# A change to a kernel

A Trainium2 kernel in raw Bass. Each change is traced through the code before it is run; then its result is given, and at the end why.

## The inputs

From the reference program:

~~~python
kernel_name = 'mk_decoder_preln_d2_seqx_r4_d5b6ad'
~~~

The reference program's inputs, by name, type and shape:

~~~text
x: float32 [4, 512, 256]
ctx_512: float32 [4, 1024, 128]
L0_attn_Wq: float32 [256, 256]
L0_attn_bq: float32 [256]
L0_attn_Wk: float32 [256, 256]
L0_attn_bk: float32 [256]
L0_attn_Wv: float32 [256, 256]
L0_attn_bv: float32 [256]
L0_xattn_Wk: float32 [256, 256]
L0_xattn_bk: float32 [256]
L0_xattn_Wq: float32 [256, 256]
L0_xattn_bq: float32 [256]
L0_xattn_Wv: float32 [256, 256]
L0_xattn_bv: float32 [256]
L0_xattn_Wck: float32 [128, 256]
L0_xattn_bck: float32 [256]
L0_xattn_Wcq: float32 [256, 256]
L0_xattn_bcq: float32 [256]
L0_xattn_Wcv: float32 [128, 256]
L0_xattn_bcv: float32 [256]
L0_xattn_Wp: float32 [256, 256]
L0_xattn_bp: float32 [256]
L0_ffn_weight: float32 [256, 256]
L0_ffn_bias: float32 [256]
L1_attn_W_qkv: float32 [256, 768]
L1_attn_b_qkv: float32 [768]
L1_attn_W_out: float32 [256, 256]
L1_attn_b_out: float32 [256]
L1_attn_w_sur: float32 [256]
L1_attn_b_sur: float32 []
L1_attn_threshold: float32 []
L1_xattn_ln1_g: float32 [256]
L1_xattn_ln1_b: float32 [256]
L1_xattn_ln2_g: float32 [256]
L1_xattn_ln2_b: float32 [256]
L1_xattn_a1_wq: float32 [16, 256, 32]
L1_xattn_a1_wk: float32 [16, 256, 32]
L1_xattn_a1_wv: float32 [16, 256, 32]
L1_xattn_a1_li1_w: float32 [512, 256]
L1_xattn_a1_li1_b: float32 [256]
L1_xattn_a1_lnx_g: float32 [256]
L1_xattn_a1_lnx_b: float32 [256]
L1_xattn_a1_lny_g: float32 [256]
L1_xattn_a1_lny_b: float32 [256]
L1_xattn_a1_ln3_g: float32 [256]
L1_xattn_a1_ln3_b: float32 [256]
L1_xattn_a1_li2_w: float32 [256, 1024]
L1_xattn_a1_li2_b: float32 [1024]
L1_xattn_a1_li3_w: float32 [1024, 256]
L1_xattn_a1_li3_b: float32 [256]
L1_xattn_a2_wq: float32 [16, 256, 32]
L1_xattn_a2_wk: float32 [16, 128, 32]
L1_xattn_a2_wv: float32 [16, 128, 32]
L1_xattn_a2_li1_w: float32 [512, 256]
L1_xattn_a2_li1_b: float32 [256]
L1_xattn_a2_lnx_g: float32 [256]
L1_xattn_a2_lnx_b: float32 [256]
L1_xattn_a2_lny_g: float32 [128]
L1_xattn_a2_lny_b: float32 [128]
L1_xattn_a2_ln3_g: float32 [256]
L1_xattn_a2_ln3_b: float32 [256]
L1_xattn_a2_li2_w: float32 [256, 1024]
L1_xattn_a2_li2_b: float32 [1024]
L1_xattn_a2_li3_w: float32 [1024, 256]
L1_xattn_a2_li3_b: float32 [256]
L1_ffn_Wg: float32 [256, 8]
L1_ffn_bg: float32 [8]
L1_ffn_W1: float32 [8, 256, 1024]
L1_ffn_b1: float32 [8, 1024]
L1_ffn_W2: float32 [8, 1024, 256]
L1_ffn_b2: float32 [8, 256]
~~~

## The kernel

This version passes the check below. Parts that the changes do not touch are left out, as marked.

~~~python
from contextlib import ExitStack, contextmanager
import concourse.bass as bass
from concourse import mybir
F32 = mybir.dt.float32
BF16 = mybir.dt.bfloat16
U32 = mybir.dt.uint32
ALU = mybir.AluOpType
ACT = mybir.ActivationFunctionType
AX = mybir.AxisListType
P = 128
B, T, C = 4, 512, 256
TC, CC = 1024, 128
QT, KT, CT = T // P, C // P, TC // P
H, J = 16, 4
HG, W = H // J, 32
D16 = C // H
BANK = 512
# ... lines 18 to 78 left out
def decoder_layers(nc, es, dram, x5, psum, ident, nhalf, b1c):
# ... lines 80 to 107 left out
    Ccol, at, column_of = {}, 0, {}
    for a in ("a1", "a2"):
        for n, k in (("lnx_g", 2), ("lnx_b", 2), ("lny_g", 2 if a == "a1" else 1),
                     ("lny_b", 2 if a == "a1" else 1), ("ln3_g", 2), ("ln3_b", 2), ("li2_b", 8)):
            Ccol[f"L1_xattn_{a}_{n}"] = cols[:, at:at + k]
            column_of[f"L1_xattn_{a}_{n}"] = (at, k)
            at += k
    n_cols = at
# ... lines 116 to 307 left out
    def keep_running(pe, times, bank, at=3 * P):
        for _ in range(times):
            pe.matmul(psum[:, bank, at:at + P], ident[:, :], ident[:, :], start=True, stop=True, skip_group_check=True)
    def norm(tag, src, dst=None, turns=(), gain=None, n=QT, width=C, also=None, first=None, more=(), idle=(0, 0)):
        kts = width // P
        passes = [(src, dst, gain)] + list(more)
        jobs, before, loading = first or ((), None, None)
        names = ("dc", "var_ready", "rstd_ready", "normed", "turned", "raw_turned", "summed", "made",
                 "prepared", "pc")
        with stage(nc, tag, *names) as (block, dc, var_ready, rstd_ready, normed, turned, raw_turned,
# ... lines 318 to 358 left out
            def bank(t, k):
                i = t * kts + k if kts == 1 else k * n + t
# ... lines 361 to 363 left out
            if turns or also is not None or jobs:
                @block.tensor
                def _(pe):
# ... lines 367 to 381 left out
                    for t in range(n):
                        pe.wait_ge(normed, n * (len(passes) - 1) + t + 1)
                        for k in range(kts):
# ... lines 385 to 388 left out
                def _(act):
                    if not turns:
                        return
                    banks = n * kts // 4
                    if also is not None:
                        act.wait_ge(raw_turned, 1)
                        act.copy(also.rearrange("p k (a n) -> p (k a) n", n=BANK), psum[:, 4:4 + banks, :])
                    act.wait_ge(turned, 1)
                    per = banks // kts
                    for target, g, b_ in turns:
                        tv = target.rearrange("p k (a n) -> p k a n", n=BANK)
                        for k in range(kts):
                            src_ = psum[:, k * per:(k + 1) * per, :]
                            if g is None:
                                act.copy(tv[:, k], src_)
                            else:
                                act.activation(tv[:, k], src_, ACT.Identity, bias=b_[:, k:k + 1],
                                               scale=g[:, k:k + 1])
    def products(tag, jobs, before=None, start_wait=None, storing=None):
        on = {"act": [j for j in jobs if j[0] == "act"], "dve": [j for j in jobs if j[0] == "dve"]}
        place = {}
        for i, j in enumerate(jobs):
            place[i] = (j[0], sum(1 for k in jobs[:i + 1] if k[0] == j[0]))
        with stage(nc, tag, "summed", "act_free", "dve_free", "prepared", "pc", "stored") as (
                block, summed, act_free, dve_free, prepared, pc, stored):
            free = {"act": act_free, "dve": dve_free}
            @block.tensor
            def _(pe):
                if start_wait is not None:
                    pe.wait_ge(*start_wait)
                for i, (_e, pairs, n, _f) in enumerate(jobs):
                    if i >= 8:
                        e, count = place[i - 8]
                        pe.wait_ge(free[e], count)
                    for k, (lhsT, rhs) in enumerate(pairs):
                        last = pe.matmul(psum[:, i % 8, 0:n], lhsT, rhs, start=(k == 0),
                                         stop=(k == len(pairs) - 1))
                    last.then_inc(summed, 1)
            def evacuate(eng, name):
                for i, (e, _p, n, f) in enumerate(jobs):
                    if e == name:
                        eng.wait_ge(summed, i + 1)
                        f(eng, psum[:, i % 8, 0:n]).then_inc(free[name], 1)
            @block.scalar
            def _(act):
                evacuate(act, "act")
            @block.vector
            def _(dve):
                if before is not None:
                    dve.wait_ge(prepared, 1)
                evacuate(dve, "dve")
            @block.gpsimd
            def _(pool):
                if before is not None:
                    before(pool, chained(pool, pc))
                    pool.sem_inc(prepared, 1)
            if storing is not None:
                @block.sync
                def _(sp):
                    for t in range(QT):
                        sp.wait_ge(dve_free, t + 1)
                        storing(sp, t).then_inc(stored, 16)
                    sp.wait_ge(stored, 16 * QT)
    ROWS = 96
    def into_rows(dst, resid, lhs, w, n=C):
        jobs = []
        for t in range(QT):
            pairs = [(lhs[:, k, t * P:(t + 1) * P], w[:, k, :]) for k in range(w.shape[1])]
            def f(eng, bank, t=t):
                return eng.tensor_tensor(dst[:, t, :], bank, resid[:, t, :], ALU.add)
            jobs.append(("dve", pairs, n, f))
        return jobs
    def add_rows(dst, *parts):
        def before(pool, then):
            for part in parts:
                for t in range(QT):
                    p_ = part[:, t, :] if len(part.shape) == 3 else part
                    ins = pool.tensor_tensor(dst[:, t, :], dst[:, t, :], p_, ALU.add)
                then(ins)
        return before
    q_terms = nc.dram_tensor("q_terms", [HG - 1, 2, P, T], BF16, kind="Internal").ap()
    k_terms = nc.dram_tensor("k_terms", [HG - 1, 2, P, TC], BF16, kind="Internal").ap()
    a2_terms = nc.dram_tensor("a2_terms", [HG - 1, 2, P, TC], BF16, kind="Internal").ap()
# ... lines 472 to 487 stand in the diff
        order = list(range(kts))[::-1] if anti else list(range(kts))
        steps = [(g, kt) for g in range(HG) for kt in order]
        units = [(t, j, h) for t in range(QT) for j in range(J) for h in range(halves)]
        NU, nm = len(units), QT * J
        def of_group(g):
            return [("q", g, 0)] + ([] if terms is not None else [("k", g, h) for h in range(halves)])
        def of_tiles(a, b):
            return [("v", t, 0) for t in range(a, b)]
        first = of_group(0)
        if terms is None:
            jobs = first + of_group(1) + of_tiles(0, kts // 4) + of_group(2) + of_tiles(kts // 4, kts // 2) + \
                of_group(3) + of_tiles(kts // 2, kts)
        else:
            jobs = first + of_group(1) + of_group(2) + of_group(3)
        per_group = len(first)
        stored_of_group = 64 if terms is None else 32
        BEHIND = 4
        quads = [(t, h) for t in range(QT) for h in range(halves)]
        events = [("quad", 0, u) for u in range(len(quads))]
        for g in range(1, HG):
            mine = [("one", g, u) for u in range(NU)]
            events += mine[:BEHIND] + [("turn", g - 1, 0)] + mine[BEHIND:]
        events.append(("turn", HG - 1, 0))
        banks_of, used, free_at = [], {}, []
        for i, (kind, g, u) in enumerate(events):
            if kind == "quad":
                b0 = 0 if terms is not None and u >= HG - 1 and u % 2 else 4
                banks_of.append(list(range(b0, b0 + 4)))
            else:
                banks_of.append([4 + i % 2])
            free_at.append(max([used.get(b, -1) for b in banks_of[i]]) + 1)
            for b in banks_of[i]:
                used[b] = i
        turn_at = [events.index(("turn", g, 0)) for g in range(HG)]
        last_at = [turn_at[g] - 1 - (BEHIND if g + 1 < HG else 0) for g in range(HG)]
        n_before = turn_at[0] + 1
        before = list(range(n_before))
        early, during = spread_events(turn_at, kts)
        in_a_quad, since, asked = 3 if terms is None else 2, 0, 0
        then_event = []
        for kind, _g, _h in jobs[len(first):]:
            since += (wq if kind == "q" else wk if kind == "k" else wv).shape[1]
            take = (asked == 0 or since >= in_a_quad) and asked < n_before
            then_event.append(take)
            if take:
                asked, since = asked + 1, 0
        pad = scr[:, 0:nm * W // 2].bitcast(BF16).rearrange("p (m w) -> p m w", w=W)
        at = nm * W // 2
        found, at = scr[:, at:at + 2 * nm], at + 2 * nm
        left1, left2 = scr[:, at:at + nm], scr[:, at + nm:at + 2 * nm]
        three = scr[:, at + 2 * nm:at + 2 * nm + 3 * nm // 2].bitcast(BF16).rearrange("p (i m) -> p i m", i=3)
        low = xo[:, 0:2, :].rearrange("p a n -> p (a n)").bitcast(BF16).rearrange("p (s n) -> p s n", s=2)
        size = 2 * T + 2 * n_keys
        Qh, Qm, Kh, Km = [], [], [], []
        for s in range(2):
            o = s * size
            Qh.append(parts2[:, o:o + T])
            Qm.append(parts2[:, o + T:o + 2 * T])
            Kh.append(parts2[:, o + 2 * T:o + 2 * T + n_keys])
            Km.append(parts2[:, o + 2 * T + n_keys:o + size])
        def whole(kind, g, h):
            return QTg[:, g, :] if kind == "q" else KTg[:, g, h * BANK:(h + 1) * BANK]
        def high(kind, g, h):
            return Qh[g % 2] if kind == "q" else Kh[g % 2][:, h * BANK:(h + 1) * BANK]
        def middle(kind, g, h):
            return Qm[g % 2] if kind == "q" else Km[g % 2][:, h * BANK:(h + 1) * BANK]
        def ring(i):
            return psum[:, banks_of[i][0], :]
        with stage(nc, tag, "projected", "taken", "split_by_pool", "stored", "placed_a", "placed_b", "measured", "freed",
                   "dc", "pads_zero", "split", "scored", "exped", "masked", "weighed", "lifted", "divided") as (
                block, projected, taken, split_by_pool, stored, placed_a, placed_b, measured, freed,
                dc, pads_zero, split, scored, exped, masked, weighed, lifted, divided):
            placed = (placed_a, placed_b)
            @block.sync
            def _(sp):
                def place_q(g):
                    for r, i in enumerate((0, 1, 0)):
                        sp.dma_start(MQ[W * r:W * r + W, g % 2, :, :],
                                     q_terms[g - 1, i].rearrange("(j p) n -> p j n", j=J)).then_inc(placed[g % 2], 16)
                def place_k(g, kept):
# ... lines 568 to 592 left out
            def _(pe):
# ... lines 594 to 607 left out
                def event(i):
                    kind, g, u = events[i]
                    if free_at[i]:
                        pe.wait_ge(freed, free_at[i])
                    if kind == "turn":
                        pe.wait_ge(split, g + 1)
                        for t in range(QT):
                            last = pe.transpose(ring(i).bitcast(BF16)[:, t * P:(t + 1) * P],
                                                pad[:, t * J:(t + 1) * J, :].rearrange("p j w -> p (j w)"), identb[:, :])
                        last.then_inc(measured, 1)
                        return
                    if kind == "quad":
                        t, h = quads[u]
                        b0 = banks_of[i][0]
                        pe.wait_ge(taken, 2 + h if terms is None else 1 if b0 else len(jobs))
                        for j in range(J):
                            r = W * j
                            last = pe.matmul(psum[:, b0 + j, :], QTg[r:r + W, g, t * P:(t + 1) * P],
                                             KTg[r:r + W, g, h * BANK:(h + 1) * BANK], start=True, stop=True)
                        last.then_inc(measured, 1)
                        return
                    t, j, h = units[u]
                    if u == 0:
                        pe.wait_ge(placed[g % 2], 96 * ((g + 1) // 2))
                    pe.matmul(ring(i), MQ[0:ROWS, g % 2, j, t * P:(t + 1) * P],
                              MK[0:ROWS, g % 2, j, h * BANK:(h + 1) * BANK], start=True, stop=True).then_inc(measured, 1)
                def score(n):
                    g, kt = steps[n]
                    if n:
                        pe.wait_ge(exped, 2 * n)
                    if kt == order[0]:
                        pe.wait_ge(freed, turn_at[g] + 1)
                    for j in range(J):
                        pe.matmul(psum[:, j, :], KTg[W * j:W * j + W, g, kt * P:(kt + 1) * P], QTg[W * j:W * j + W, g, :],
                                  start=True, stop=False)
                    for j in range(J):
                        last = pe.matmul(psum[:, j, :], ones_b[W * j:W * j + W, :], low[W * j:W * j + W, g % 2, :],
                                         start=False, stop=True)
                    last.then_inc(scored, 1)
                def weigh(n):
                    g, kt = steps[n]
                    first_, final = kt == order[0], kt == order[-1]
                    pe.wait_ge(exped, 2 * n + 2)
                    if anti:
                        pe.wait_ge(masked, 2 * n + 2)
                    if first_ and g:
                        pe.wait_ge(lifted, 2 * g)
                    for j in range(J):
                        lhsT = V[:, kt, g * P + W * j:g * P + W * j + W]
                        slot = (2 * n + j // 2) % 4
                        o = psum[W * j:W * j + W, 6, :]
                        if anti:
                            if kt:
                                pe.matmul(o[:, 0:kt * P], lhsT, prob[:, slot, j % 2, 0:kt * P],
                                          start=first_, stop=False, skip_group_check=True)
                            pe.matmul(o[:, kt * P:(kt + 1) * P], lhsT, pm[:, slot, j % 2, :],
                                      start=False, stop=final, skip_group_check=True)
                        else:
                            pe.matmul(o, lhsT, prob[:, slot, j % 2, :], start=first_, stop=final, skip_group_check=True)
                def add_up(n):
                    g, kt = steps[n]
                    for j in range(J):
                        last = pe.matmul(psum[W * j:W * j + W, 7, :], ones_f[:, :], prob[:, (2 * n + j // 2) % 4, j % 2, :],
                                         start=(kt == order[0]), stop=(kt == order[-1]), skip_group_check=True)
                    last.then_inc(weighed, 1)
                if wait is not None:
                    pe.wait_ge(*wait)
                for i in range(len(first)):
                    project(i)
                queue = list(before)
                for i in range(len(first), len(jobs)):
                    project(i)
                    if then_event[i - len(first)]:
                        event(queue.pop(0))
                for ev in queue:
                    event(ev)
                pe.wait_ge(taken, len(jobs))
                score(0)
                for ev in early:
                    event(ev)
# ... lines 688 to 698 stand in the diff
            def _(act):
                act.preload_act_table_set("natural_log_exp_and_others")
                for i, (kind, g, h) in enumerate(jobs):
                    act.wait_ge(projected, i + 1)
                    bank = psum[:, i % 4, :]
                    if kind == "v":
                        act.copy(V[:, g, :], bank).then_inc(taken, 1)
                        continue
                    if g == 0:
                        act.copy(whole(kind, g, h), bank).then_inc(taken, 1)
                        continue
                    if g >= 3 and kind == "q":
                        act.wait_ge(stored, stored_of_group * (g - 2))
                    act.copy(whole(kind, g, h), bank)
                    act.copy(high(kind, g, h), bank).then_inc(taken, 1)
                for n, (g, kt) in enumerate(steps):
                    for p in range(2):
                        i = 2 * n + p
                        act.wait_ge(scored, n + 1)
                        if n >= 2:
                            act.wait_ge(weighed, n - 1)
                        act.activation(prob[:, i % 4, :, :], psum[:, 2 * p:2 * p + 2, :], ACT.Exp, scale=scale).then_inc(exped, 1)
            @block.gpsimd
            def _(pool):
                pool.memset(pad[:, :, :], 0.0).then_inc(pads_zero, 1)
                for i, (kind, g, h) in enumerate(jobs):
                    if kind == "v" or g == 0:
                        continue
                    pool.wait_ge(taken, i + 1)
                    pool.tensor_tensor(middle(kind, g, h), whole(kind, g, h), high(kind, g, h),
                                       ALU.subtract).then_inc(split_by_pool, 1)
                if anti:
                    for n, (g, kt) in enumerate(steps):
                        for p in range(2):
                            i = 2 * n + p
                            pool.wait_ge(exped, i + 1)
                            if n >= 2:
                                pool.wait_ge(weighed, n - 1)
                            pool.affine_select(pm[:, i % 4, :, :], prob[:, i % 4, :, kt * P:(kt + 1) * P], [[0, 2], [-1, P]],
                                               ALU.is_gt, 0.0, base=0, channel_multiplier=1).then_inc(masked, 1)
            @block.vector
            def _(dve):
                then = chained(dve, dc)
                def event(i):
                    kind, g, u = events[i]
                    dve.wait_ge(measured, i + 1)
                    if kind == "turn":
                        if g >= 2:
                            dve.wait_ge(scored, (g - 1) * kts)
                        dve.tensor_copy(low[:, g % 2, :], ring(i).bitcast(BF16)[:, 0:T]).then_inc(freed, 1)
                        return
                    if kind == "quad":
                        t, h = quads[u]
                        c = h * nm + t * J
                        b0 = banks_of[i][0]
                        dve.tensor_reduce(found[:, c:c + J], psum[:, b0:b0 + 4, :], AX.X, ALU.max).then_inc(freed, 1)
                    else:
                        t, j, h = units[u]
                        c = h * nm + t * J + j
                        dve.tensor_reduce(found[:, c:c + 1], ring(i), AX.X, ALU.max).then_inc(freed, 1)
                    if i == last_at[g]:
                        split_maxima(g, i)
                def split_maxima(g, i):
                    m = found[:, 0:nm]
                    dve.wait_ge(freed, i + 1)
                    if halves == 2:
                        then(dve.tensor_tensor(m, m, found[:, nm:2 * nm], ALU.max))
                    then(dve.tensor_copy(three[:, 0, :], m))
                    then(dve.tensor_tensor(left1, m, three[:, 0, :], ALU.subtract))
                    then(dve.tensor_copy(three[:, 1, :], left1))
                    then(dve.tensor_tensor(left2, left1, three[:, 1, :], ALU.subtract))
                    then(dve.tensor_copy(three[:, 2, :], left2))
                    if g == 0:
                        dve.wait_ge(pads_zero, 1)
                    dve.tensor_scalar(pad[:, :, 0:3], three[:, :, :].rearrange("p i m -> p m i"), -1.0, None,
                                      ALU.mult).then_inc(split, 1)
# ... lines 775 to 781 stand in the diff
                        part = slice(s * P, (s + 1) * P)
                        if s == 0:
                            dve.wait_ge(lifted, 2 * g)
                        then(dve.reciprocal(rs[:, part], rs[:, part]))
                        if s == 3:
                            dve.tensor_tensor(yT[:, g - 1, :], ob[:, :], rs[:, :], ALU.mult).then_inc(divided, 1)
                    if s == kts - 1 and g + 1 < HG:
                        dve.wait_ge(weighed, n + 1)
                        if g:
                            dve.wait_ge(divided, g)
                        dve.tensor_copy(ob[:, :], psum[:, 6, :]).then_inc(lifted, 1)
                        dve.tensor_copy(rs[:, :], psum[:, 7, :]).then_inc(lifted, 1)
    def narrow_heads(tag, q, k, v, V, n_keys, QTg, KTg, MQ, MK, causal=False, add=None):
        (wq, bq, srcQ), (wk, bk, srcK), wv = q, k, v
        kts, halves, scale = n_keys // P, n_keys // BANK, D16 ** -0.5
        steps = [(g, kt) for g in range(HG) for kt in range(kts)]
        units = [(t, j, h) for t in range(QT) for j in range(J) for h in range(halves)]
        NU, nm = len(units), QT * J
        def of_group(g):
            return [("q", g, 0)] + [("k", g, h) for h in range(halves)]
        def of_tiles(a, b):
            return [("v", t, 0) for t in range(a, b)]
        first, twos = of_group(0), kts // 2
        jobs = first + of_group(1) + of_tiles(0, twos // 2) + of_group(2) + of_group(3) + of_tiles(twos // 2, twos)
        per_group = 1 + halves
        BEHIND = 4
        quads = [(t, h) for t in range(QT) for h in range(halves)]
        events = [("quad", 0, u) for u in range(len(quads))]
        for g in range(1, HG):
            mine = [("one", g, u) for u in range(NU)]
            events += mine[:BEHIND] + [("turn", g - 1, 0)] + mine[BEHIND:]
        events.append(("turn", HG - 1, 0))
        banks_of, used, free_at = [], {}, []
        for i, (kind, g, u) in enumerate(events):
            banks_of.append([4, 5, 6, 7] if kind == "quad" else [4 + i % 2])
            free_at.append(max([used.get(b, -1) for b in banks_of[i]]) + 1)
            for b in banks_of[i]:
                used[b] = i
        turn_at = [events.index(("turn", g, 0)) for g in range(HG)]
        last_at = [turn_at[g] - 1 - (BEHIND if g + 1 < HG else 0) for g in range(HG)]
        n_before = turn_at[0] + 1
        before = list(range(n_before))
        early, during = spread_events(turn_at, kts)
        in_a_quad, since, asked = 3, 0, 0
        then_event = []
        for kind, _g, _h in jobs[len(first):]:
            since += (wq if kind == "q" else wk if kind == "k" else wv).shape[1]
            take = (asked == 0 or since >= in_a_quad) and asked < n_before
            then_event.append(take)
            if take:
                asked, since = asked + 1, 0
        pad = sm.rearrange("p (m w) -> p m w", w=W)
        found = stats[:, :, :].rearrange("p a b -> p (a b)")[:, 0:2 * nm]
        size = 2 * T + 2 * n_keys
        Qh, Qm, Kh, Km = [], [], [], []
        for s in range(2):
            o = s * size
            Qh.append(parts2[:, o:o + T])
            Qm.append(parts2[:, o + T:o + 2 * T])
            Kh.append(parts2[:, o + 2 * T:o + 2 * T + n_keys])
            Km.append(parts2[:, o + 2 * T + n_keys:o + size])
        def whole(kind, g, h):
            return QTg[:, g, :] if kind == "q" else KTg[:, g, h * BANK:(h + 1) * BANK]
        def high(kind, g, h):
            return Qh[g % 2] if kind == "q" else Kh[g % 2][:, h * BANK:(h + 1) * BANK]
        def middle(kind, g, h):
            return Qm[g % 2] if kind == "q" else Km[g % 2][:, h * BANK:(h + 1) * BANK]
        def keys_of(t):
            return (t + 1) * P if causal else BANK
        def first_query(kt):
            return kt * P if causal else 0
        def ring(i):
            return psum[:, banks_of[i][0], :]
        with stage(nc, tag, "projected", "taken", "split_by_pool", "stored", "placed_a", "placed_b", "measured", "freed",
                   "dc", "pads_zero", "pads_one", "negated", "scored", "exped", "masked", "weighed", "lifted",
                   "gathered", "inverted", "spread_in", "divided") as (
                block, projected, taken, split_by_pool, stored, placed_a, placed_b, measured, freed,
                dc, pads_zero, pads_one, negated, scored, exped, masked, weighed, lifted,
                gathered, inverted, spread_in, divided):
            placed = (placed_a, placed_b)
# ... lines 862 to 879 left out
            def _(pe):
# ... lines 881 to 900 left out
                              start=True, stop=False, skip_group_check=True)
                def event(i):
                    kind, g, u = events[i]
                    if free_at[i]:
                        pe.wait_ge(freed, free_at[i])
                    if kind == "turn":
                        pe.wait_ge(negated, g + 1)
                        for t in range(QT):
                            last = pe.transpose(ring(i)[:, t * P:(t + 1) * P],
                                                pad[:, t * J:(t + 1) * J, :].rearrange("p j w -> p (j w)"), ident[:, :])
                        last.then_inc(measured, 1)
                        return
                    if kind == "quad":
                        t, h = quads[u]
                        n = keys_of(t)
                        pe.wait_ge(taken, 2 + h)
                        if causal:
                            for j in range(J):
                                hide_later_keys(psum[:, 4 + j, :], t)
                        for j in range(J):
                            r = W * j
                            last = pe.matmul(psum[:, 4 + j, 0:n], QTg[r:r + W, g, t * P:(t + 1) * P],
                                             KTg[r:r + W, g, h * BANK:h * BANK + n], start=not causal, stop=True,
                                             skip_group_check=True)
                        last.then_inc(measured, 1)
                        return
                    t, j, h = units[u]
                    n = keys_of(t)
                    if u == 0:
                        pe.wait_ge(placed[g % 2], 96 * ((g + 1) // 2))
                    if causal:
                        hide_later_keys(ring(i), t)
                    pe.matmul(ring(i)[:, 0:n], MQ[0:ROWS, g % 2, j, t * P:(t + 1) * P],
                              MK[0:ROWS, g % 2, j, h * BANK:h * BANK + n], start=not causal, stop=True,
                              skip_group_check=True).then_inc(measured, 1)
                def score(n):
                    g, kt = steps[n]
                    q0 = first_query(kt)
                    if n:
                        pe.wait_ge(exped, 2 * n)
                    if kt == 0:
                        pe.wait_ge(freed, turn_at[g] + 1)
                    for j in range(J):
                        last = pe.matmul(psum[:, j, q0:T], KTg[W * j:W * j + W, g, kt * P:(kt + 1) * P],
                                         QTg[W * j:W * j + W, g, q0:T], start=True, stop=True)
                    last.then_inc(scored, 1)
                def weigh(n):
                    g, kt = steps[n]
                    q0 = first_query(kt)
                    pe.wait_ge(exped, 2 * n + 2)
                    if causal:
                        pe.wait_ge(masked, 2 * n + 2)
                    if n == 0:
                        pe.wait_ge(pads_one, 1)
                    if kt == 0 and g >= 2:
                        pe.wait_ge(divided, g - 1)
                    for j in range(J):
                        last = pe.matmul(psum[W * j:W * j + W, 6 + g % 2, q0:T],
                                         V[:, kt, g * P + W * j:g * P + W * j + W],
                                         prob[:, (2 * n + j // 2) % 4, j % 2, q0:T],
                                         start=(kt == 0), stop=(kt == kts - 1), skip_group_check=True)
                    last.then_inc(weighed, 1)
                def gather(g):
                    pe.wait_ge(lifted, g + 1)
                    gather_sums(pe, g, gathered)
                for i in range(len(first)):
                    project(i)
                queue = list(before)
                for i in range(len(first), len(jobs)):
                    project(i)
                    if then_event[i - len(first)]:
                        event(queue.pop(0))
                for ev in queue:
                    event(ev)
                pe.wait_ge(taken, len(jobs))
                score(0)
                for ev in early:
                    event(ev)
                for n, (g, kt) in enumerate(steps):
                    if n + 1 < len(steps):
# ... lines 981 to 992 stand in the diff
            @block.scalar
            def _(act):
                act.preload_act_table_set("natural_log_exp_and_others")
                for i, (kind, g, h) in enumerate(jobs):
                    act.wait_ge(projected, i + 1)
                    bank = psum[:, i % 4, :]
                    if kind == "v":
                        for a in range(2):
                            last = act.copy(V[:, 2 * g + a, :].rearrange("p (h w) -> p h w", w=W)[:, :, 0:D16],
                                            bank[:, a * C:(a + 1) * C].rearrange("p (h w) -> p h w", w=D16))
                        last.then_inc(taken, 1)
                        continue
                    bias = (bq if kind == "q" else bk)[:, g:g + 1]
                    if g == 0:
                        act.activation(whole(kind, g, h), bank, ACT.Identity, bias=bias).then_inc(taken, 1)
                        continue
                    if g >= 3 and kind == "q":
                        act.wait_ge(stored, 64 * (g - 2))
                    act.activation(whole(kind, g, h), bank, ACT.Identity, bias=bias)
                    act.activation(high(kind, g, h), bank, ACT.Identity, bias=bias).then_inc(taken, 1)
                for n, (g, kt) in enumerate(steps):
                    q0 = first_query(kt)
                    for p in range(2):
                        i = 2 * n + p
                        act.wait_ge(scored, n + 1)
                        if n >= 2:
                            act.wait_ge(weighed, n - 1)
                        act.activation(prob[:, i % 4, :, q0:T], psum[:, 2 * p:2 * p + 2, q0:T], ACT.Exp,
                                       scale=scale).then_inc(exped, 1)
            @block.gpsimd
            def _(pool):
                pool.memset(pad[:, :, :], 0.0).then_inc(pads_zero, 1)
                for i, (kind, g, h) in enumerate(jobs):
                    if kind == "v" or g == 0:
                        continue
                    pool.wait_ge(taken, i + 1)
                    pool.tensor_tensor(middle(kind, g, h), whole(kind, g, h), high(kind, g, h),
                                       ALU.subtract).then_inc(split_by_pool, 1)
                if causal:
                    for n, (g, kt) in enumerate(steps):
                        for p in range(2):
                            i = 2 * n + p
                            pool.wait_ge(exped, i + 1)
                            d = prob[:, i % 4, :, kt * P:(kt + 1) * P]
                            pool.affine_select(d, d, [[0, 2], [1, P]], ALU.is_ge, 0.0, base=0,
                                               channel_multiplier=-1).then_inc(masked, 1)
            @block.vector
            def _(dve):
                then = chained(dve, dc)
                def event(i):
                    kind, g, u = events[i]
                    dve.wait_ge(measured, i + 1)
                    if kind == "turn":
                        dve.tensor_tensor(QTg[:, g, :], QTg[:, g, :], ring(i), ALU.add).then_inc(freed, 1)
                        return
                    if kind == "quad":
                        t, h = quads[u]
                        c = h * nm + t * J
                        dve.tensor_reduce(found[:, c:c + J], psum[:, 4:8, 0:keys_of(t)], AX.X, ALU.max).then_inc(freed, 1)
                    else:
                        t, j, h = units[u]
                        c = h * nm + t * J + j
                        dve.tensor_reduce(found[:, c:c + 1], ring(i)[:, 0:keys_of(t)], AX.X, ALU.max).then_inc(freed, 1)
                    if i == last_at[g]:
                        negate_maxima(g, i)
                def negate_maxima(g, i):
                    m = found[:, 0:nm]
                    dve.wait_ge(freed, i + 1)
                    if halves == 2:
                        then(dve.tensor_tensor(m, m, found[:, nm:2 * nm], ALU.max))
                    if g == 0:
                        dve.wait_ge(pads_zero, 1)
                    dve.tensor_scalar(pad[:, :, 0], m, -1.0, None, ALU.mult).then_inc(negated, 1)
                    dve.wait_ge(negated, g + 1)
                dve.memset(V[:, :, :].rearrange("p t (h w) -> p (t h) w", w=W)[:, :, D16:W], 1.0).then_inc(pads_one, 1)
# ... lines 1068 to 1080 stand in the diff
                        dve.tensor_copy(ob[:, :], psum[:, 6 + g % 2, :]).then_inc(lifted, 1)
                invert(dve, HG - 1, gathered, inverted)
                divide(dve, then, HG - 1, spread_in, divided, 0, add)
    def gather_sums(pe, g, gathered):
        for t in range(QT):
            last = pe.matmul(psum[:, 6 + g % 2, t * J:(t + 1) * J], ob[:, t * P:(t + 1) * P], pads_of[:, :],
                             start=True, stop=True, skip_group_check=True)
        last.then_inc(gathered, 1)
    def invert(dve, g, gathered, inverted):
        dve.wait_ge(gathered, g + 1)
        dve.reciprocal(inverse[:, :], psum[:, 6 + g % 2, 0:QT * J]).then_inc(inverted, 1)
        dve.wait_ge(inverted, 2 * g + 1)
        dve.tensor_copy(rs.rearrange("p (m w) -> p m w", w=W),
                        inverse[:, :].unsqueeze(2).to_broadcast([P, QT * J, W])).then_inc(inverted, 1)
    def spread_inverses(pe, g, inverted, spread_in):
        pe.wait_ge(inverted, 2 * g + 2)
        for t in range(QT):
            last = pe.matmul(psum[:, 6 + g % 2, t * P:(t + 1) * P], rs[:, t * P:(t + 1) * P], ident[:, :],
                             start=True, stop=True, skip_group_check=True)
        last.then_inc(spread_in, 1)
    def divide(dve, then, g, spread_in, divided, g0=0, add=None):
        bank = psum[:, 6 + g % 2, :]
        dve.wait_ge(spread_in, g + 1)
        if add is None:
            dve.tensor_tensor(yT[:, g0 + g, :], ob[:, :], bank, ALU.mult).then_inc(divided, 1)
        else:
            then(dve.tensor_tensor(ob[:, :], ob[:, :], bank, ALU.mult))
            dve.scalar_tensor_tensor(yT[:, g0 + g, :], ob[:, :], add[:, g0 + g:g0 + g + 1],
                                     yT[:, g0 + g, :], ALU.add, ALU.add).then_inc(divided, 1)
        dve.wait_ge(divided, g + 1)
    e = Shared()
    e.Ccol, e.R, e.ROWS, e.V, e.Vc, e.add_rows, e.amax = \
        Ccol, R, ROWS, V, Vc, add_rows, amax
    e.whole_heads, e.stack, e.colQK, e.nhalf, e.minus_one = whole_heads, stack, colQK, nhalf, minus_one
    e.keep_running = keep_running
    e.narrow_heads, e.avg, e.bA, e.bD, e.cT, e.cnT, e.colB = \
        narrow_heads, avg, bA, bD, cT, cnT, colB
    e.dram, e.hT, e.ident, e.into_rows, e.load_qkv = \
        dram, hT, ident, into_rows, load_qkv
    e.mlp_loaded, e.nc, e.norm, e.ob, e.gather_sums, e.invert, e.spread_inverses, e.divide, e.identb = \
        mlp_loaded, nc, norm, ob, gather_sums, invert, spread_inverses, divide, identb
    e.mv, e.eps_var, e.rstd = mv, eps_var, rstd
    e.rows_in, e.load_x, e.load_context, e.context, e.normed_context, e.scr = \
        rows_in, load_x, load_context, context, normed_context, scr
    e.load_kv, e.kv_loaded, e.a2_stored, e.a2_terms, e.a2_keys, e.a2_values = \
        load_kv, kv_loaded, a2_stored, a2_terms, a2_keys, a2_values
    e.parts2, e.prob, e.products, e.psum,  e.quantise, e.stats, e.hide_below = \
        parts2, prob, products, psum, quantise, stats, hide_below
    e.q_stack, e.rs, e.rscale, e.scal, e.scale, e.slot_loaded, e.sm, e.small = \
        q_stack, rs, rscale, scal, scale, slot_loaded, sm, small
    e.vbig, e.w1k, e.w1q, e.w1v, e.w2k = \
        vbig, w1k, w1q, w1v, w2k
    e.w2q, e.w2v, e.wA, e.wBck, e.wBcq, e.wBcv, e.wBk = \
        w2q, w2v, wA, wBck, wBcq, wBcv, wBk
    e.wBp, e.wBq, e.wBv, e.wC, e.wD, e.wDo, e.w_li1 = \
        wBp, wBq, wBv, wC, wD, wDo, w_li1
    e.w_li2, e.w_li3, e.w_sur, e.work, e.x, e.x5, e.xT = \
        w_li2, w_li3, w_sur, work, x, x5, xT
    e.xa, e.xh, e.xo, e.yT, e.yT2 = \
        xa, xh, xo, yT, yT2
    with nc.Fori(0, B, hint_back_edge=True) as b:
        batch(e, b)
    with stage(nc, "after", "unused") as (block, _u):
        @block.sync
        def _(sp):
            sp.wait_ge(slot_loaded[0], 48)
            sp.wait_ge(rows_in, 32)
def batch(e, b):
    nc, dram, psum, R, Ccol, ident = e.nc, e.dram, e.psum, e.R, e.Ccol, e.ident
    x, xh, xa, xo, xT, yT2, yT = e.x, e.xh, e.xa, e.xo, e.xT, e.yT2, e.yT
    one = bass.ds(b, 1)
    following = bass.ds((b + 1) & (B - 1), 1)
    a2 = "L1_xattn_a2_"
    beginning(e, (Ccol[a2 + "lny_g"], Ccol[a2 + "lny_b"]))
    landmark_attention(e)
    last_products = hyperbolic_attention(e, fp6_linear(e, standard_attention(e)))
    a1 = "L1_xattn_a1_"
    twice_normed(e, last_products, (R["L1_xattn_ln1_g"], R["L1_xattn_ln1_b"]),
                 [(xT, Ccol[a1 + "lnx_g"], Ccol[a1 + "lnx_b"]), (yT2, Ccol[a1 + "lny_g"], Ccol[a1 + "lny_b"])])
    work, stack = e.work, e.stack
# ... lines 1161 to 1265 left out
def mlp_unit(e, i, target, storing=None, then_norms=None, following=None):
# ... lines 1267 to 1279 left out
    if then_norms is not None:
        (gain, bias_row), final = then_norms
        outs.append(final)
# ... lines 1283 to 1734 left out
def hyperbolic_attention(e, first):
# ... lines 1736 to 1881 left out
    near.append(e.xh[:, :, :].rearrange("p t n -> p (t n)"))
# ... lines 1883 to 2079 left out
    for t in range(QT):
# ... lines 2081 to 2083 left out
        jobs.append((pairs, f))
# ... lines 2085 to 2471 left out
~~~

## The check

Each version is built for the chip and then run in the instruction-level simulator with its race detector on. The run must end, and the outputs must be finite and agree with the reference within bounds. A version can fail by a data race, a semaphore race, a deadlock, NaN or inf, wrong values, a read of memory that it has not written, or a refusal by the build. The simulator fills memory that was never written with NaN and refuses most reads of bytes that still belong to an earlier tile. The race detector takes semaphore waits and drains, with what follows from them, as order. Queue order serves between TensorE's matmuls and transposes, except in the row-tile case below; on another engine it does not order a compute instruction's write after an earlier compute instruction's read, whatever the distance. It also counts as data races, when nothing orders them, two engines on one PSUM bank and 32-partition quadrant, reads included; two matmuls from different row tiles of one tiling mode into one bank and quadrant; and two Pool instructions in which different Q7 cores both read or both write the same 16 partitions, the cores being counted from each operand's start partition. A wait on an engine's compute instruction covers its earlier compute instructions. Most reads of SBUF or PSUM bytes last written under another tensor's name are refused, padding included.

## Change 1, to the kernel above

~~~diff
--- before.py
+++ after.py
@@ -472,16 +472,15 @@
     a2_keys = nc.dram_tensor("a2_keys", [P, HG * TC], F32, kind="Internal").ap()
     a2_values = nc.dram_tensor("a2_values", [P, CT * 2 * C], F32, kind="Internal").ap()
     def spread_events(turn_at, kts):
-        at = turn_at[0] + 1 + 4
-        early, during = list(range(turn_at[0] + 1, at)), []
+        n_events, at = turn_at[-1] + 1, turn_at[0] + 1 + 4
+        early, places = list(range(turn_at[0] + 1, at)), [[] for _ in range(2 * HG * kts)]
         for g in range(1, HG):
-            n_steps = kts - 1 if g == 1 else kts
-            for i in range(n_steps):
-                upto = at + -(-(turn_at[g] + 1 - at) // (n_steps - i))
-                during.append(list(range(at, upto)))
+            first_place, last_place = max(0, 2 * kts * (g - 1) - 1), 2 * (kts * g - 1)
+            for i in range(first_place, last_place + 1):
+                upto = at + -(-(turn_at[g] + 1 - at) // (last_place + 1 - i))
+                places[i] = list(range(at, upto))
                 at = upto
-        during += [[] for _ in range(HG * kts - len(during))]
-        return early, during
+        return early, [(places[2 * n], places[2 * n + 1]) for n in range(HG * kts)]
     def whole_heads(tag, q, k, v, V, n_keys, QTg, KTg, MQ, MK, anti=False, wait=None, loading=None, terms=None):
         (wq, srcQ), (wk, srcK), wv = q, k, v
         kts, halves, scale = n_keys // P, n_keys // BANK, W ** -0.5
@@ -688,11 +687,11 @@
                 for n in range(len(steps)):
                     if n + 1 < len(steps):
                         score(n + 1)
-                    for ev in during[n][:2]:
+                    for ev in during[n][0]:
                         event(ev)
                     weigh(n)
                     add_up(n)
-                    for ev in during[n][2:]:
+                    for ev in during[n][1]:
                         event(ev)
                 keep_running(pe, 5, 5)
             @block.scalar
@@ -775,7 +774,7 @@
                 for ev in before + early:
                     event(ev)
                 for n, (g, kt) in enumerate(steps):
-                    for ev in during[n]:
+                    for ev in during[n][0] + during[n][1]:
                         event(ev)
                     s = n % kts
                     if g and s < 4:
@@ -981,12 +980,12 @@
                         score(n + 1)
                     if kt == 1 and g:
                         gather(g - 1)
-                    for ev in during[n][:2]:
+                    for ev in during[n][0]:
                         event(ev)
                     weigh(n)
                     if kt == 2 and g:
                         spread_inverses(pe, g - 1, inverted, spread_in)
-                    for ev in during[n][2:]:
+                    for ev in during[n][1]:
                         event(ev)
                 gather(HG - 1)
                 spread_inverses(pe, HG - 1, inverted, spread_in)
@@ -1068,13 +1067,13 @@
                 for ev in before + early:
                     event(ev)
                 for n, (g, kt) in enumerate(steps):
-                    for ev in during[n][:2]:
+                    for ev in during[n][0]:
                         event(ev)
                     if kt == 1 and g:
                         invert(dve, g - 1, gathered, inverted)
                     if kt == 3 and g:
                         divide(dve, then, g - 1, spread_in, divided, 0, add)
-                    for ev in during[n][2:]:
+                    for ev in during[n][1]:
                         event(ev)
                     if kt == kts - 1:
                         dve.wait_ge(weighed, n + 1)
~~~

### Trace

1. The diff by hunk.
 - `spread_events`: the per-step lists become `2 * HG * kts` half-step `places`, paired as `(places[2n], places[2n+1])`. It touches event indices only.
 - `whole_heads` PE loop: `during[n][:2]` and `[2:]` become `during[n][0]` and `[1]`. Through `event` this touches PSUM banks 4 and 5, `measured` and `freed`.
 - `whole_heads` DVE loop: it runs `during[n][0] + during[n][1]`, touching `found`, `pad`, `low`, `freed` and `split`.
 - `narrow_heads` PE loop: the same split around `weigh(n)`.
 - `narrow_heads` DVE loop: the same split around `invert` and `divide`.

2. Shape of the result. `early` is still a list, and the second value has `HG * kts` pairs of lists. Every printed use of `during` indexes `[0]` or `[1]`, and every step has a pair. With `kts = 8`, `len(places)` is 64 and the largest `last_place` is `2*(24-1) = 46`, in range. `n_events` is never used. No indexing error arises.

3. Event numbers for `n_keys = 1024`: `kts = 8`, `halves = 2`, `NU = 4*4*2 = 32`, with 8 quads at indices 0 to 7. Group 1 contributes four ones at 8..11, turn 0 at 12, then 28 ones at 13..40. Group 2 contributes ones at 41..44, turn 1 at 45, ones at 46..73. Group 3 contributes ones at 74..77, turn 2 at 78, ones at 79..106. The final turn is 107. So `turn_at = [12, 45, 78, 107]`, `at = 17` and `early = 13..16`.

4. Distribution for g = 1. `first_place = max(0, 2*8*0 - 1) = 0` and `last_place = 2*(8*1 - 1) = 14`, so 15 places share events 17..45, which are 29 events. Place 0 takes ceil(29/15) = 2, namely 17 and 18; place 1 takes ceil(27/14) = 2; place 7 takes ceil(15/8) = 2, namely 31 and 32; place 13 takes ceil(3/2) = 2, namely 43 and 44; place 14 takes ceil(1/1) = 1, namely event 45. Event 45 is turn 1, and place 14 is `during[7][0]`.
 For g = 2, `first_place = 15`, which is `during[7][1]`, and `last_place = 30`, which is `during[15][0]`. For g = 3 the range is 31..46, ending at `during[23][0]`. No place belongs to two groups, and no event is dropped or repeated.

5. Are PE and DVE events still issued in the same order? PE takes `[0]`, then `weigh` and `add_up`, then `[1]`; DVE takes `[0] + [1]`. Both walk events upward, so `measured >= i + 1` still names event i. The order of counts closes that question.

6. Does the turn of group g still come before the score that waits on it? PE runs, per step, `score(n + 1)` first, then `for ev in during[n][0]`, then `weigh(n)`. Trip n = 0 issues `score(1)`, with kt not `order[0]`, so no `freed` wait arises. A middle trip n = 3 issues `score(4)`, which waits only `exped >= 8`. Trip n = 7 issues `score(8)`: `steps[8]` is `(1, order[0])`, so `if kt == order[0]: pe.wait_ge(freed, turn_at[g] + 1)` is `freed >= 46`.

7. Who can bring `freed` to 46? Only DVE events increment it, once each: `tensor_reduce(...).then_inc(freed, 1)` for quads and ones, and `tensor_copy(low...).then_inc(freed, 1)` for turns. `split_maxima` only waits on it. Events 0..44 yield 45. The 46th increment is event 45, which DVE starts with `dve.wait_ge(measured, 46)`. The 46th `measured` increment is the last transpose of PE's own event 45, placed in `during[7][0]`, after `score(8)` in PE's program. PE stands at the wait, and the transpose that would release it lies behind it on the same engine.

8. Could reordering rescue it? The Trainium skill's TensorE page says only LDWEIGHTS is pulled ahead, while matmuls start and complete in program order, and the transpose is such a matmul. A wait in PE's stream is not passed by the later transpose. The cycle is PE `freed >= 46`, then DVE `measured >= 46`, then PE event 45.

9. Comparison with the old spreading: for g = 1 it used `n_steps = kts - 1 = 7`, so events ended in `during[6]`, issued in trip 6, ahead of `score(8)` in trip 7. For g = 2 it used eight more lists, 7..14, ending before `score(16)` in trip 15. The new last place is one half-step later than that, on the wrong side of the score.

10. Does the case of 512 keys escape, by leaving the last place empty? `kts = 4`, `halves = 1`, `NU = 16`, 4 quads; turn 0 is 8, turn 1 is 4 + 17 + 4 = 25, and `at = 13`. Events 13..25 number 13 over places 0..6: 2, 2, 2, 2, 2, 2, 1. Place 6 holds event 25 and is `during[3][0]`; trip 3 issues `score(4)` first, waiting `freed >= 26`. The same cycle forms.

11. `narrow_heads` has `score(n + 1)` before `during[n][0]` as well, and its `score` waits `freed >= turn_at[g] + 1` when `kt == 0`. Its event list has the same layout, and its turn on DVE also waits `measured`. Causality changes widths and not counts, so it stalls likewise at the first group change.

12. Races met before the stall? Banks 4 and 5 are still guarded by `free_at[i]` against `freed`. For `low`, turn 1 writes half 1, which no earlier score reads; turns 2 and 3 keep the `scored` wait. In the narrow DVE loop, `invert` at step `kts + 1` comes after the stall. The SP placement lines and the left-out stages do not appear, but none can add to `freed`, since every increment printed is DVE's and the semaphore belongs to the stage. No new unordered access shows before trip `kts - 1`.

13. Forecast: the self-wait in PE is certain on every schedule and occurs in the first attention stage that runs either helper, at the change from group 0 to group 1. No race or value fault precedes it in the printed lines. The run is expected to stop in a deadlock.

Verdict before the run: it deadlocks (chance of passing: 2 in 100).

### Result

The version deadlocked.

~~~text
DeadlockException: Deadlock detected!
simulate(): machine quiescent with 45 timeline(s) still parked — deadlock:
  core 0 I-1003: parked on SemWait { wait: SyncWait { sync_type: semaphore, id: 158, ant_name: Some("Ba_freed"), wait_mode: sem_ge_imm, wait_value: Some(26), wait_reg: None }, receive_overhead_ns: 29 }
  core 0 I-1340: parked on SemWait { wait: SyncWait { sync_type: semaphore, id: 163, ant_name: Some("Ba_scored"), wait_mode: sem_ge_imm, wait_value: Some(5), wait_reg: None }, receive_overhead_ns: 4 }
  core 0 I-1443: parked on SemWait { wait: SyncWait { sync_type: semaphore, id: 164, ant_name: Some("Ba_exped"), wait_mode: sem_ge_imm, wait_value: Some(9), wait_reg: None }, receive_overhead_ns: 35 }
[cut]
~~~

## Trying a fix

Step 10 found it: PE's score(4) parks on Ba_freed 26, with event 25 in during[3][0] behind it. Ba_scored 5 is ACT, Ba_exped 9 the Pool mask, both downstream; the message is cut. `last_place` is one half-step late, for both helpers.

~~~diff
--- before.py
+++ after.py
@@ -476,5 +476,5 @@
         early, places = list(range(turn_at[0] + 1, at)), [[] for _ in range(2 * HG * kts)]
         for g in range(1, HG):
-            first_place, last_place = max(0, 2 * kts * (g - 1) - 1), 2 * (kts * g - 1)
+            first_place, last_place = max(0, 2 * kts * (g - 1) - 1), 2 * (kts * g - 1) - 1
             for i in range(first_place, last_place + 1):
                 upto = at + -(-(turn_at[g] + 1 - at) // (last_place + 1 - i))
~~~

Turn g now ends by during[kts * g - 2][1], one trip before score(kts * g). At kts = 4, events 13 to 25 fill places 0 to 5 and place 6 stays empty; PE and DVE still walk the same order. DVE's waits on weighed, gathered and spread_in find PE's half issued earlier. The remaining risk is a left-out line that depends on the spreading, or a race hidden behind the stall. Chance of passing: 91 in 100.

The patched version passed the check.

The pass confirms that ending each group one half-step earlier cures the stall, and that no second fault lay behind it in the check; the patched version was not run on a chip. The half-step pairing stays. What is given up is one place per group: `2 * kts * g - 2` is now empty. `first_place` could start one place earlier to fill it between groups, since that place follows the previous turn.

## Why change 1 failed

The rule that decides the case comes from the code: the turn of group g must stand in a trip before the one that issues `score(kts * g)`, because a wait in PE's stream cannot be released by a transpose later in that stream.

The earlier kernel was protected by `n_steps = kts - 1 if g == 1 else kts`, which ended each group in the trip before that score. A chip would hang too, since the Trainium skill's hang page lists unsatisfiable semaphore waits as a cause (not run on a chip).

The trace in hindsight. The forecast was right. Steps 6 and 7 decided it with the 1024-key numbers, and step 10 gave the case that the message reports. In the message `Ba_freed` has id 158 and `Ba_scored` id 163, five apart, as the two names are in the list of `narrow_heads`; in the list of `whole_heads` they are four apart. If `stage`, which is left out, numbers its semaphores in the order of the names, Ba comes from `narrow_heads`, and the result bears out step 11 as well. The stall in `whole_heads` and the one at 1024 keys were not shown separately; the patched version passed with the one shared line of `spread_events` changed. Step 12 rested partly on left-out lines.

To carry over. When a change moves work among trips of an in-order engine's loop, check for each group that every instruction of that engine on which a wait's count depends, directly or through another engine, is issued ahead of the wait in its stream. Here `score(n + 1)` stands ahead of `during[n][0]`, so the turn has to be in an earlier trip.
